# A change to a kernel

A Trainium2 kernel in Tile for eight cores. Each change is traced through the code before it is run; then its result is given, and at the end why.

## The inputs

From the reference program:

~~~python
kernel_name = 'mk_adj_ffn_d1_adj_r2_b4f3a0'
_drawn_inputs = setup_float32
def setup_float32(seed: int=0):
    np.random.seed(seed)
    _w = jnp.asarray
    def _rec_inputs():
        import jax
        import jax.numpy as jnp
        _gk = jax.random.key(0)
        x = -0.0002928 + 1 * jax.random.normal(jax.random.fold_in(_gk, 1), (3327, 256), jnp.float32)
        _a = jax.random.bernoulli(jax.random.fold_in(_gk, 2), 0.00480914, (3327, 3327))
        _af = _a.astype(jnp.float32)
        adj = _af
        return (x, adj)
    x, adj = _rec_inputs()
    def _L0_gnn_setup():
        import jax, jax.numpy as jnp
        import numpy as np
        N = 4096
        D_IN = 256
        HEADS = 8
        DPH = 256 // HEADS
        EDGE_P = 0.01
        key = jax.random.key(0)
        k1, k2, k3 = jax.random.split(key, 3)
        H = jax.random.normal(k1, (N, D_IN), dtype=jnp.float32)
        adj = (jax.random.uniform(k2, (N, N)) < EDGE_P).astype(jnp.float32)
        limit = float(np.sqrt(6.0 / (D_IN + DPH)))
        W = jax.random.uniform(k3, (HEADS, D_IN, DPH), jnp.float32, -limit, limit)
        b = jnp.zeros((HEADS, DPH), jnp.float32)
        return {'H': H, 'adj': adj, 'W': W, 'b': b}
    _L0_gnn_all = _L0_gnn_setup()
    _L0_gnn_in = {k: v for k, v in _L0_gnn_all.items() if k in ('W', 'b')}
    del _L0_gnn_all
    def _L0_ffn_setup():
        import jax, jax.numpy as jnp
        import numpy as np
        B, S, D, H, E = (4, 512, 256, 1024, 8)
        key = jax.random.key(0)
        ks = jax.random.split(key, 7)
        scale = 1.0 / np.sqrt(D)
        return {'x': jax.random.normal(ks[0], (B, S, D), dtype=jnp.float32), 'Wg': jax.random.normal(ks[1], (D, E), dtype=jnp.float32) * scale, 'bg': jnp.zeros((E,), dtype=jnp.float32), 'W1': jax.random.normal(ks[2], (E, D, H), dtype=jnp.float32) * scale, 'b1': jnp.zeros((E, H), dtype=jnp.float32), 'W2': jax.random.normal(ks[3], (E, H, D), dtype=jnp.float32) * (1.0 / np.sqrt(H)), 'b2': jnp.zeros((E, D), dtype=jnp.float32)}
    _L0_ffn_all = _L0_ffn_setup()
    _L0_ffn_in = {k: v for k, v in _L0_ffn_all.items() if k in ('Wg', 'bg', 'W1', 'b1', 'W2', 'b2')}
    del _L0_ffn_all
    return {'x': x, 'adj': adj, 'L0_gnn_W': _L0_gnn_in['W'], 'L0_gnn_b': _L0_gnn_in['b'], 'L0_ffn_Wg': _L0_ffn_in['Wg'], 'L0_ffn_bg': _L0_ffn_in['bg'], 'L0_ffn_W1': _L0_ffn_in['W1'], 'L0_ffn_b1': _L0_ffn_in['b1'], 'L0_ffn_W2': _L0_ffn_in['W2'], 'L0_ffn_b2': _L0_ffn_in['b2']}
def setup_float32(seed=0):
    import zlib
    import numpy as np
    out = dict(_drawn_inputs(seed))
    spreads = {'L0_gnn_b': (0.0, 0.403),
     'L0_ffn_bg': (0.0, 0.721),
     'L0_ffn_b1': (0.0, 0.8),
     'L0_ffn_b2': (0.0, 0.8)}
    factors = {}
    for name, (base, spread) in spreads.items():
        noise = np.random.default_rng([zlib.crc32(name.encode()), seed]).standard_normal(out[name].shape)
        drawn = base * np.exp(spread * noise) if base else spread * noise
        out[name] = jnp.asarray(drawn.astype(out[name].dtype))
    for name, factor in factors.items():
        out[name] = (out[name] * factor).astype(out[name].dtype)
    return out
def setup_inputs():
    return {k: jnp.asarray(v).astype(jnp.bfloat16) for k, v in setup_float32(0).items()}
~~~

## The kernel

This version passes the check below. Parts that the changes do not touch are left out, as marked.

~~~python
import numpy as np
import ml_dtypes
import concourse.bass as bass
import concourse.tile as tile
from concourse import mybir
from concourse.libnrt import PhysicalAddress, get_dma_mask_from_physical, logical_to_physical_core_id
F32, BF16, F16, I32 = mybir.dt.float32, mybir.dt.bfloat16, mybir.dt.float16, mybir.dt.int32
ALU = mybir.AluOpType
ACTF = mybir.ActivationFunctionType
AX = mybir.AxisListType
ET = mybir.EngineType
N, D, E, H = 3327, 256, 8, 1024
TP, NT = 104, 4
R = TP * NT
NC = 26
GROUPS = [(c, min(c + 4, NC)) for c in range(0, NC, 4)]
CAP = 64
NOV = 6
EARLY = 5
NJ = 2 * NOV
NQ = 7
NL = E // 2 + NOV
SLOTS = NQ * 2 * CAP
FAR = 4096.0
CODE = 512
EPS = 1e-5
def row_start(r):
    return r * (N - R) // 7
def input_shard_spec():
    return {}
def _consts():
    c = np.zeros((128, 128 + TP + 128 + 128 + TP), np.float32)
    c[:, :128] = np.eye(128)
    k, m = np.meshgrid(np.arange(TP), np.arange(TP), indexing="ij")
    c[:TP, 128:128 + TP] = (k < m)
    c[:, 128 + TP:256 + TP] = 1.0
    c[:, 256 + TP:384 + TP] = 1.0 / D
    c[:, 384 + TP:] = np.eye(128)[:, :TP]
    c[TP, 384 + TP:] = 1.0
    w8 = np.tile(8.0 - np.arange(E), NT)
    late = np.arange(E) >= EARLY
    jr = (np.arange(NJ)[:, None] - NOV * late[None, :]).reshape(-1)
    thr = np.tile(np.arange(1, NOV + 1) * CAP, E)
    ex = (np.arange(E)[None, :] - EARLY * (np.arange(NJ) >= NOV)[:, None]).reshape(-1)
    k64 = CODE * np.arange(E) - 2048 - (FAR + CAP * (E - 1)) - CAP * NOV * late
    f = np.concatenate([w8, jr, thr, ex, np.arange(E) != EARLY, k64])
    f = np.broadcast_to(f, (128, f.size))
    f = np.concatenate([f, np.arange(128)[:, None] + 128 * np.arange(NL)[None, :]], axis=1)
    return c.astype(ml_dtypes.bfloat16), np.ascontiguousarray(f.astype(np.float32))
def kernel(tc, ins, outs):
    nc = tc.nc
    V, S, G, PE = nc.vector, nc.scalar, nc.gpsimd, nc.tensor
    out = outs[0]
    x, adj = ins["x"], ins["adj"]
    cb, cf = _consts()
    cb_d = nc.inline_tensor(cb, name="cb")
    cf_d = nc.inline_tensor(cf, name="cf")
    with (
        tc.sbuf_pool(name="const", bufs=1) as cp,
        tc.sbuf_pool(name="big", bufs=1) as bp,
        tc.sbuf_pool(name="work", bufs=3) as wp,
        tc.psum_pool(name="pp", bufs=1) as pp,
        tc.manual_schedule(),
    ):
        cbf = cp.tile([128, cb.shape[1]], BF16, name="cbf")
# ... lines 66 to 70 left out
        xr = bp.tile([128, NC, D], BF16, name="xr")
        at = bp.tile([128, NC, R], BF16, name="at")
        def chunk_row(c):
            return 128 * c - (c >= 4)
        def load_x(c0, c1, eng=S):
            lo = chunk_row(c0)
            eng.dma_start(xr[:, c0:c1, :], x[lo:lo + (c1 - c0) * 128, :].rearrange("(c p) d -> p c d", p=128))
        def load_adj(c0, c1):
            lo = chunk_row(c0)
            nc.sync.dma_start_transpose(at[:, c0:c1, :], adj[bass.ds(start, R), lo:lo + (c1 - c0) * 128])
        xl = bp.tile([TP + 1, NT, D], BF16, name="xl")
        gw = cp.tile([128, 2, 8, 32], BF16, name="gw")
        gwf = [gw[:, k, :, :].rearrange("p h e -> p (h e)") for k in range(2)]
        br = cp.tile([82, 128], BF16, name="br")
        wg = cp.tile([128, 2, E], BF16, name="wg")
        bg = cp.tile([128, E], BF16, name="bg")
        cfs = cp.tile([128, cf.shape[1]], F32, name="cfs")
        G.dma_start(br[0:64, :], ins["L0_ffn_b1"][:, :].rearrange("e (c p) -> (e c) p", p=128))
        G.dma_start(br[64:80, :], ins["L0_ffn_b2"][:, :].rearrange("e (c p) -> (e c) p", p=128))
        G.dma_start(br[80:82, :], ins["L0_gnn_b"][:, :].rearrange("h e -> (h e)").rearrange("(c p) -> c p", p=128))
        G.dma_start(wg[:], ins["L0_ffn_Wg"][:, :].rearrange("(k p) e -> p k e", p=128))
        G.dma_start(xl[TP:TP + 1, :, :], ins["L0_gnn_b"][:, :].rearrange("h e -> (h e)").unsqueeze(0).unsqueeze(0)
                    .broadcast_to([1, NT, D]))
        G.dma_start(bg[:], ins["L0_ffn_bg"][:].unsqueeze(0).broadcast_to([128, E]))
        def load_gw(k):
            nc.sync.dma_start(gw[:, k, :, :], ins["L0_gnn_W"][:, k * 128:(k + 1) * 128, :].rearrange("h p e -> p h e"))
        w1 = [bp.tile([128, n, 2, H], BF16, name=f"w1{i}") for i, n in enumerate((EARLY, E - EARLY))]
        w2 = [bp.tile([128, n, 8, D], BF16, name=f"w2{i}") for i, n in enumerate((EARLY, E - EARLY))]
        def at_place(w, p):
            return w[p // EARLY][:, p % EARLY]
        pmi = cp.tile([1, 1], I32, name="pmi")
        def load_w(p, packed):
            e = nc.sync.snap((packed // 8 ** (7 - p)) % 8, min_val=0, max_val=7)
            nc.sync.dma_start(at_place(w1, p), ins["L0_ffn_W1"][bass.ds(e, 1)].rearrange("o (k p) h -> p (o k) h", p=128))
            nc.sync.dma_start(at_place(w2, p), ins["L0_ffn_W2"][bass.ds(e, 1)].rearrange("o (c p) d -> p (o c) d", p=128))
        load_x(0, 2, nc.sync)
        load_x(2, 4)
        load_x(4, 12)
        S.preload_act_table_set("natural_log_exp_and_others")
        pid = nc.sync.partition_id()
        start = nc.sync.snap((pid * (N - R)) // 7, min_val=0, max_val=N - R)
        load_adj(*GROUPS[0])
        load_adj(*GROUPS[1])
        nc.sync.dma_start(cbf[:], cb_d[:, :])
        load_x(*GROUPS[3], nc.sync)
        load_gw(0)
        load_gw(1)
        load_adj(*GROUPS[2])
        nc.sync.dma_start(xl[0:TP, :, :], x[bass.ds(start, R), :].rearrange("(t p) d -> p t d", t=NT))
        load_x(*GROUPS[4], nc.sync)
        load_adj(*GROUPS[3])
        load_x(*GROUPS[5], nc.sync)
        def load_rest():
            load_adj(*GROUPS[4])
            load_x(*GROUPS[6], nc.sync)
            load_adj(*GROUPS[5])
            nc.sync.dma_start(cfs[:], cf_d[:, :])
            packed = nc.values_load(pmi[0:1, 0:1], engines=(ET.SP,), min_val=0, max_val=8 ** 8 - 1)
            load_adj(*GROUPS[6])
            for p in range(E):
                load_w(p, packed)
        codes = cp.tile([128, E * CAP], F16, name="codes")
        iota = cp.tile([128, NJ * CAP], F16, name="iota")
        ident16 = cp.tile([TP, TP], F16, name="ident16")
        w8v = cfs[0:TP, 0:32].rearrange("p (t e) -> p t e", e=E)
        jrs = cfs[:, 32:128].rearrange("p (j e) -> p j e", e=E)
        thrs = cfs[:, 128:176].rearrange("p (e i) -> p e i", i=NOV)
        exs = cfs[:, 176:272].rearrange("p (j e) -> p j e", e=E)
        on8 = cfs[:, 272:280]
        k64 = cfs[:, 280:288]
        iop = cfs[:, 288:288 + NL]
        wov1 = bp.tile([128, 4, 2, H], BF16, name="wov1")
        wov2 = bp.tile([128, 4, 8, D], BF16, name="wov2")
        xn = bp.tile([128, NC, D], BF16, name="xn")
        zt = bp.tile([128, 2, R], BF16, name="zt")
        epst = cp.tile([128, 1], F32, name="epst")
        G.memset(epst[:], EPS)
        warm = cp.tile([128, 512], BF16, name="warm")
        V.memset(warm[:], 0.0)
        zrow = warm[0:1, 0:64]
        x2 = [pp.tile([TP, 2, D], F32, name=f"x2{i}") for i in range(2)]
        def misc(shape, dtype, name):
            return pp.tile(shape, dtype, name=name, tag="misc")
        wps = misc([128, 512], F32, "wps")
        for _ in range(15):
            PE.matmul(wps[:], lhsT=warm[:, 0:128], rhs=warm[:], start=True, stop=True)
        def rstd_of(var, n, p, tag):
            r = wp.tile([p, n], F32, name="rstd", tag=tag)
            S.activation(r[:], var, ACTF.Ln, bias=epst[0:p, :])
            S.activation(r[:], r[:], ACTF.Exp, scale=-0.5)
            return r
        NE = ["AVGA", "VAGA"] + ["AAGV"] * 4 + ["VA"]
        def stats(g, prev):
            c0, c1 = GROUPS[g]
            n = c1 - c0
            st = wp.tile([128, n, 6], F32, name="st", tag="st")
            mv = wp.tile([128, n, 2], F32, name="mv", tag="mv")
            for i in range(n):
                V.bn_stats(st[:, i, :], xr[:, c0 + i, :])
                if i == 1 and prev is not None:
                    minus(*prev)
                if g >= 2:
                    next(steps, None)
            for i in range(n):
                V.bn_aggr(mv[:, i, :], st[:, i, :])
                if g >= 2:
                    next(steps, None)
            return mv
        def scales(g, mv):
            n = GROUPS[g][1] - GROUPS[g][0]
            rstd = rstd_of(mv[:, :, 1], n, 128, "rstd")
            nmr = wp.tile([128, n], F32, name="nmr", tag="nmr")
            return mv, rstd, nmr
        def minus(mv, rstd, nmr):
            V.scalar_tensor_tensor(nmr[:], mv[:, :, 0], -1.0, rstd[:], op0=ALU.mult, op1=ALU.mult)
        def norm(g, sts):
            mv, rstd, nmr = sts
            c0, c1 = GROUPS[g]
            for c in range(c0, c1):
                i = c - c0
                m = NE[g][i]
                if m == "A":
                    S.activation(xn[:, c, :], xr[:, c, :], ACTF.Identity,
                                 bias=nmr[:, i:i + 1], scale=rstd[:, i:i + 1])
                else:
                    (V if m == "V" else G).tensor_scalar(
                        xn[:, c, :], xr[:, c, :], mv[:, i, 0:1], rstd[:, i:i + 1],
                        op0=ALU.subtract, op1=ALU.mult)
                if c == 4:
                    V.memset(xn[0:1, c, :], 0.0)
        nbc = cp.tile([128, E, 10], F32, name="nbc")
        nbp = cp.tile([128, E, 10], F32, name="nbp")
        bp8 = cp.tile([128, 4, 10, E], F32, name="bp8")
        gbc = cp.tile([128, 2], F32, name="gbc")
        ia = cp.tile([128, E, E], F32, name="ia")
        ib = cp.tile([128, E, E], F32, name="ib")
        G.iota(ia[:], [[1, E], [0, E]], base=0, channel_multiplier=0, allow_small_or_imprecise_dtypes=True)
        G.iota(ib[:], [[0, E], [1, E]], base=0, channel_multiplier=0, allow_small_or_imprecise_dtypes=True)
        r0 = cp.tile([128, E, E], F32, name="r0")
        r1 = cp.tile([128, E, E], F32, name="r1")
        place = cp.tile([128, E], F32, name="place")
        op8 = cp.tile([128, E, E], F32, name="op8")
        crow = cp.tile([1, NT * E], BF16, name="crow")
        lrow = cp.tile([128, E], F32, name="lrow")
        eights = cp.tile([1, E], F32, name="eights")
        G.memset(eights[:], 8.0)
        xlt = bp.tile([128, 2, R], BF16, name="xlt")
        wgh = cp.tile([128, 2, 2, E], BF16, name="wgh")
        gh = cp.tile([128, 2, 2, E], BF16, name="gh")
        with (
            tc.psum_pool(name="ptr", bufs=2) as ptr,
            tc.psum_pool(name="pz", bufs=1) as pz,
        ):
            zps = [pz.tile([128, R], F32, name=f"zps{k}") for k in range(2)]
            def mac(c):
                for k in range(2):
                    PE.matmul(zps[k][:], lhsT=xn[:, c, k * 128:(k + 1) * 128], rhs=at[:, c, :],
                              start=(c == 0), stop=(c == NC - 1))
            def split(dst, src):
                V.tensor_copy(dst[:, 0, :, :], src)
                V.tensor_tensor(dst[:, 1, :, :], src, dst[:, 0, :, :], op=ALU.subtract)
            pr = {}
            def prep_a():
                pr["cm"] = misc([128, 128], BF16, "cmpb")
                PE.transpose(pr["cm"][:, 0:82], br[:], ident[0:82, 0:82])
                pr["wtp"] = ptr.tile([128, 2, D], BF16, name="wtp", tag="tr")
                for a in range(2):
                    for k in range(2):
                        PE.transpose(pr["wtp"][:, a, k * 128:(k + 1) * 128], gwf[k][:, a * 128:(a + 1) * 128], ident)
            def prep_b():
                pb = pr["cm"]
                V.tensor_scalar(nbc[:, :, 0:8], pb[:, 0:64].rearrange("p (e c) -> p e c", c=8),
                                -1.0, None, op0=ALU.mult)
                V.tensor_scalar(nbc[:, :, 8:10], pb[:, 64:80].rearrange("p (e c) -> p e c", c=2),
                                -1.0, None, op0=ALU.mult)
                V.tensor_copy(gbc[:], pb[:, 80:82])
                pr["wt"] = cp.tile([128, 2, D], BF16, name="wt")
                S.copy(pr["wt"][:], pr["wtp"][:])
            def places():
                b1 = bg[:].unsqueeze(1).broadcast_to([128, E, E])
                b0 = bg[:].unsqueeze(2).broadcast_to([128, E, E])
                r2 = cp.tile([128, E, E], F32, name="r2")
                pm = cp.tile([1, E, E], F32, name="pm")
                pr1 = cp.tile([1, E], F32, name="pr1")
                pr2 = cp.tile([1, E], F32, name="pr2")
# ... lines 256 to 270 left out
            def biases(h):
                G.tensor_tensor(bp8[:], op8[:, 4 * h:4 * h + 4].unsqueeze(2).broadcast_to([128, 4, 10, E]),
                                nbc[:].rearrange("p e c -> p c e").unsqueeze(1).broadcast_to([128, 4, 10, E]), op=ALU.mult)
            def biases2(h):
                V.tensor_reduce(nbp[:, 4 * h:4 * h + 4, :], bp8[:], axis=AX.X, op=ALU.add)
            def prep_c():
                pr["cm"] = misc([128, E], F32, "cm")
                for k in range(2):
                    PE.matmul(pr["cm"][:], lhsT=onesd, rhs=wg[:, k, :], start=(k == 0), stop=(k == 1))
                pr["xl"] = ptr.tile([128, 2, R], BF16, name="xltp", tag="tr")
                for k in range(2):
                    for t in range(NT):
                        PE.transpose(pr["xl"][:, k, t * TP:(t + 1) * TP], xl[0:TP, t, k * 128:(k + 1) * 128],
                                     ident[0:TP, 0:TP])
            def prep_d():
                wgc = cp.tile([128, 2, E], F32, name="wgc")
                V.tensor_tensor(wgc[:], wg[:], pr["cm"][:].unsqueeze(1).broadcast_to([128, 2, E]), op=ALU.subtract)
                split(wgh, wgc[:])
                for k in range(2):
                    S.activation(xlt[:, k, :], pr["xl"][:, k, :], ACTF.Identity, bias=gbc[:, k:k + 1])
            def prep_e():
                gp = misc([128, 2, E], F32, "gp")
                wt = pr["wt"]
                for k in range(2):
                    for a in range(2):
                        for h in range(2):
                            PE.matmul(gp[:, k, :], lhsT=wt[:, a, k * 128:(k + 1) * 128], rhs=wgh[:, h, a, :],
                                      start=(a == 0 and h == 0), stop=(a == 1 and h == 1))
                pr["gp"] = gp
            def prep_f():
                gs = cp.tile([128, 2, E], F32, name="gs")
                V.tensor_copy(gs[:], pr["gp"][:])
                split(gh, gs[:])
            def prep_x2():
                for i in range(2):
                    PE.matmul(x2[i][:].rearrange("p t d -> p (t d)"), lhsT=ident1,
                              rhs=xl[:, 2 * i:2 * i + 2, :].rearrange("p t d -> p (t d)"), start=True, stop=False)
            def prep_lg():
                lg = misc([TP, NT, 2, E], F32, "lg")
                PE.matmul(lg[:].rearrange("p t h e -> p (t h e)"), lhsT=ones[0:1, 0:TP], rhs=zrow,
                          start=True, stop=False)
                for t in range(NT):
                    for k in range(2):
                        PE.matmul(lg[:, t, :, :], lhsT=xlt[:, k, t * TP:(t + 1) * TP], rhs=wgh[:, :, k, :],
                                  start=False, stop=False)
                return lg
            steps = places()
            sts = {}
            NG = len(GROUPS)
# ... lines 320 to 354 left out
            HR = R // 2
# ... lines 356 to 358 left out
        G.iota(codes[:], [[CODE, E], [1, CAP]], base=-2048, channel_multiplier=0, allow_small_or_imprecise_dtypes=True)
        G.iota(iota[:], [[1, NJ * CAP]], base=E * CAP, channel_multiplier=0, allow_small_or_imprecise_dtypes=True)
        G.tensor_copy(ident16[:], ident[0:TP, 0:TP])
        xn2 = bp.tile([TP, NT, D], BF16, name="xn2")
        P = bp.tile([TP, NT, SLOTS], BF16, name="P")
        PT = bp.tile([128, NQ, R], BF16, name="PT")
        slB = bp.tile([128, R], F16, name="slB")
        xs = bp.tile([128, NQ, 2, 128], BF16, name="xs")
        yb = bp.tile([128, NQ, D], BF16, name="yb")
        with (
            tc.psum_pool(name="ph", bufs=2) as ph,
            tc.psum_pool(name="p1", bufs=1) as p1,
        ):
            def misc2(shape, dtype, name):
                return p1.tile(shape, dtype, name=name, tag="yt")
            st2 = cp.tile([TP, NT, 6], F32, name="st2")
            mv2 = cp.tile([TP, NT, 2], F32, name="mv2")
# ... lines 376 to 383 left out
            def dummies(n):
                d = ph.tile([128, 512], F32, name="dmy", tag="hp")
                for _ in range(n):
                    PE.matmul(d[:], lhsT=warm[:, 0:128], rhs=warm[:], start=True, stop=True)
# ... lines 388 to 393 left out
            ls = cp.tile([TP, NT, E], F32, name="ls")
            V.tensor_copy(ls[:], lg[:, :, 0, :])
            for t in range(NT):
                V.bn_aggr(mv2[:, t, :], st2[:, t, :])
            V.tensor_tensor(ls[:], ls[:], lg[:, :, 1, :], op=ALU.add)
            rstd2 = rstd_of(mv2[:, :, 1], NT, TP, "rstd2")
            l = cp.tile([TP, NT, E], F32, name="l")
            V.tensor_tensor(l[:], ls[:], rstd2[:].unsqueeze(2).broadcast_to([TP, NT, E]), op=ALU.mult)
            nmr2 = cp.tile([TP, NT], F32, name="nmr2")
            V.tensor_tensor(l[:], l[:], bg[0:TP, :].unsqueeze(1).broadcast_to([TP, NT, E]), op=ALU.add)
            V.scalar_tensor_tensor(nmr2[:], mv2[:, :, 0], -1.0, rstd2[:], op0=ALU.mult, op1=ALU.mult)
            mx = cp.tile([TP, NT], F32, name="mx")
            V.tensor_reduce(mx[:], l[:], axis=AX.X, op=ALU.max)
            def xn2_of(t):
                S.activation(xn2[:, t, :], x2[t // 2][:, t % 2, :], ACTF.Identity,
                             bias=nmr2[:, t:t + 1], scale=rstd2[:, t:t + 1])
            xn2_of(0)
            xn2_of(1)
            def bct(a, p=TP):
                return a.unsqueeze(2).broadcast_to([p, NT, E])
            oh = cp.tile([TP, NT, E], F32, name="oh")
            ohb = cp.tile([TP, NT, E], BF16, name="ohb")
            fi = cp.tile([TP, NT], F32, name="fi")
            V.tensor_tensor(oh[:], l[:], bct(mx[:]), op=ALU.is_equal)
            V.tensor_tensor(oh[:], oh[:], w8v, op=ALU.mult)
            V.tensor_reduce(fi[:], oh[:], axis=AX.X, op=ALU.max)
            V.tensor_tensor(ohb[:], w8v, bct(fi[:]), op=ALU.is_equal)
            PE.matmul(cnt[0:TP, 0, :], lhsT=tri, rhs=ohb[:].rearrange("p t e -> p (t e)"), start=False, stop=False)
# ... lines 422 to 426 left out
            dl = cp.tile([TP, NT, E], F32, name="dl")
            V.tensor_tensor(dl[:], l[:], bct(mx[:]), op=ALU.subtract)
            S.activation(dl[:], dl[:], ACTF.Exp)
            xn2_of(2)
            xn2_of(3)
            se = cp.tile([TP, NT], F32, name="se")
            sc16 = cp.tile([TP, NT], F16, name="sc16")
            scs = cp.tile([128, NQ], F32, name="scs")
            rs = cp.tile([TP, NT, E], F32, name="rs")
            rr = cp.tile([TP, NT], F32, name="rr")
            V.tensor_tensor(rs[:], rk, ohb[:], op=ALU.mult)
            V.tensor_reduce(rr[:], rs[:], axis=AX.X, op=ALU.add)
            um = cp.tile([TP, NT], F32, name="um")
            slo = cp.tile([TP, NT], F32, name="slo")
            M = E * CAP
            def one_hots(lo, hi):
                for t in range(NT):
                    V.tensor_scalar(P[:, t, lo:hi], codes[0:TP, lo:hi], rr[:, t:t + 1], None, op0=ALU.is_equal)
            one_hots(0, 128)
            V.tensor_reduce(se[:], dl[:], axis=AX.X, op=ALU.add)
            with nc.allow_low_precision(reason="score in fp16"):
                V.reciprocal(sc16[:], se[:])
            ge = cp.tile([128, E, NOV], F32, name="ge")
            ke = cp.tile([128, E], F32, name="ke")
            ki = cp.tile([128, E], F32, name="ki")
            kx = cp.tile([128, E], F32, name="kx")
            kp = cp.tile([128, E], F32, name="kp")
            kb = cp.tile([TP, E], F32, name="kb")
            ct = cp.tile([128, E], F32, name="ct")
            lm = cp.tile([TP, NT, E], F32, name="lm")
            lim = cp.tile([TP, NT], F32, name="lim")
            shi = cp.tile([TP, NT], F32, name="shi")
            sl16 = cp.tile([TP, NT], F16, name="sl16")
            a0 = cp.tile([128, NJ, E], F32, name="a0")
            a1 = cp.tile([128, NJ, E], F32, name="a1")
            bov = cp.tile([128, 6, 10], F32, name="bov")
            bpr = bp8
            exf = cp.tile([1, NJ + 3], F32, name="exf")
            exi = cp.tile([1, NJ + 3], I32, name="exi")
            def bj(a):
                return a.unsqueeze(1).broadcast_to([128, NJ, E])
            def block_biases(js, ks):
                n = len(js)
                G.tensor_tensor(bpr[:, 0:n], a0[:, js[0]:js[0] + n].unsqueeze(2).broadcast_to([128, n, 10, E]),
                                nbp[:].rearrange("p e c -> p c e").unsqueeze(1).broadcast_to([128, n, 10, E]),
                                op=ALU.mult)
                return lambda: V.tensor_reduce(bov[:, ks[0]:ks[0] + n], bpr[:, 0:n], axis=AX.X, op=ALU.add)
            def late_one_hots(q, j):
                lo = q * 128
                for t in range(NT):
                    yield V.tensor_scalar(P[:, t, lo:lo + 128], iota[0:TP, j * CAP:j * CAP + 128], shi[:, t:t + 1], None,
                                          op0=ALU.is_equal)
            def last_tables():
                V.tensor_tensor(r0[:], op8[:], cnt[:, 1, 0:E].unsqueeze(1).broadcast_to([128, E, E]), op=ALU.mult)
                yield V.tensor_tensor(lm[:], ohb[:], lrow[0:TP, :].unsqueeze(1).broadcast_to([TP, NT, E]), op=ALU.mult)
                V.tensor_reduce(ct[:], r0[:], axis=AX.X, op=ALU.add)
                yield V.tensor_reduce(lim[:], lm[:], axis=AX.X, op=ALU.add)
                V.tensor_tensor(ge[:], ct[:].unsqueeze(2).broadcast_to([128, E, NOV]), thrs, op=ALU.is_gt)
                yield V.tensor_tensor(um[:], rr[:], lim[:], op=ALU.is_ge)
                V.tensor_reduce(ke[:], ge[:], axis=AX.X, op=ALU.add)
                yield V.scalar_tensor_tensor(slo[:], lim[:], -0.875, rr[:], op0=ALU.mult, op1=ALU.add)
                V.tensor_tensor_scan(ki[:], on8, ke[:], 0.0, op0=ALU.mult, op1=ALU.add)
                yield V.tensor_scalar(slo[:], slo[:], 312.0, None, op0=ALU.add)
                V.tensor_tensor(kx[:], ki[:], ke[:], op=ALU.subtract)
                yield V.tensor_tensor(a1[:], jrs, bj(ki[:]), op=ALU.is_ge)
                V.tensor_tensor(a0[:], jrs, bj(kx[:]), op=ALU.is_ge)
                yield V.scalar_tensor_tensor(kp[:], kx[:], float(CAP), k64, op0=ALU.mult, op1=ALU.subtract)
                V.tensor_tensor(a0[:], a0[:], a1[:], op=ALU.subtract)
                yield V.tensor_tensor(r1[0:TP], op8[0:TP].rearrange("p a e -> p e a"),
                                      kp[0:TP, :].unsqueeze(1).broadcast_to([TP, E, E]), op=ALU.mult)
                bias = block_biases(range(4), range(4))
                V.tensor_tensor(a1[0:1], a0[0:1], exs[0:1], op=ALU.mult)
                V.tensor_scalar(exf[:, NJ + 2:NJ + 3], ki[0:1, EARLY - 1:EARLY], -4.0, 0.0, op0=ALU.add, op1=ALU.max)
                V.tensor_copy(exf[:, NJ:NJ + 1], ki[0:1, EARLY - 1:EARLY])
                yield V.tensor_reduce(kb[:], r1[0:TP], axis=AX.X, op=ALU.add)
                V.tensor_reduce(exf[:, 0:NJ], a1[0:1], axis=AX.X, op=ALU.add)
                V.tensor_copy(exf[:, NJ + 1:NJ + 2], ki[0:1, E - 1:E])
                V.tensor_tensor(exf[:, NJ + 2:NJ + 3], exf[:, NJ + 2:NJ + 3], ki[0:1, E - 1:E], op=ALU.add)
                yield V.tensor_tensor(rs[:], ohb[:], kb[:].unsqueeze(1).broadcast_to([TP, NT, E]), op=ALU.mult)
                V.tensor_copy(exi[:], exf[:])
                yield V.tensor_reduce(shi[:], rs[:], axis=AX.X, op=ALU.add)
                V.scalar_tensor_tensor(slo[:], um[:], FAR, slo[:], op0=ALU.mult, op1=ALU.add)
                yield V.tensor_tensor(shi[:], shi[:], rr[:], op=ALU.add)
                yield V.scalar_tensor_tensor(shi[:], um[:], -FAR, shi[:], op0=ALU.mult, op1=ALU.add)
                V.tensor_tensor(sl16[:], slo[:], shi[:], op=ALU.min)
                yield from late_one_hots(4, 0)
                yield bias()
                broadcast_slots()
                yield from late_one_hots(5, 2)
                for q in (0, 1, 2, 4, 3, 5):
                    yield unsort_table(q, q)
            def broadcast_slots():
                sp = misc2([128, R], F32, "sp")
                for t in range(NT):
                    PE.matmul(sp[:, t * TP:(t + 1) * TP], lhsT=sl16[:, t:t + 1].broadcast_to([TP, 128]),
                              rhs=ident16[:], start=True, stop=True)
                S.copy(slB[:], sp[:])
            def unsort_table(q, ql):
                V.tensor_scalar(PT[:, q, :], slB[:], iop[:, ql:ql + 1], None, op0=ALU.is_equal)
            held = {}
            TILES = {
                "xp": lambda: p1.tile([128, 2 * 128 + 1], F32, name="xp", tag="xp"),
                "hp0": lambda: ph.tile([128, 8, CAP], F32, name="hp", tag="hp"),
                "hp1": lambda: ph.tile([128, 8, CAP], F32, name="hp", tag="hp"),
                "ht0": lambda: wp.tile([128, 8, CAP + 1], BF16, name="ht", tag="ht"),
                "ht1": lambda: wp.tile([128, 8, CAP + 1], BF16, name="ht", tag="ht"),
                "yp0": lambda: p1.tile([128, 2, CAP + 1], F32, name="yp", tag="yp"),
                "yp1": lambda: misc([128, 2, CAP + 1], F32, "yp1"),
                "ysq": lambda: wp.tile([128, 2, 128], BF16, name="ysq", tag="ysq"),
                "c1": lambda: wp.tile([128, 2], F32, name="c1", tag="c1"),
                "yt": lambda: p1.tile([128, D], BF16, name="yt", tag="yt"),
            }
            def tile_of(key):
                return held[key] if held else TILES[key]()
            def sort_first():
                xpa = p1.tile([128, 128], F32, name="xpa", tag="xp")
                xpb = p1.tile([128, 128], F32, name="xpb", tag="yp")
                for k, xp in enumerate((xpa, xpb)):
                    for t in range(NT):
                        PE.matmul(xp[:], lhsT=xn2[:, t, k * 128:(k + 1) * 128], rhs=P[:, t, 0:128],
                                  start=(t == 0), stop=(t == NT - 1))
                    (S.copy if k == 0 else V.tensor_copy)(xs[:, 0, k, :], xp[:])
                one_hots(128, 256)
                one_hots(256, M)
            def counts():
                for t in range(NT):
                    PE.matmul(cnt[:, 1, 0:E], lhsT=ones[0:TP, :], rhs=ohb[:, t, :], start=(t == 0), stop=(t == NT - 1))
            def scores(q, dst):
                for t in range(NT):
                    PE.matmul(dst, lhsT=P[:, t, q * 128:(q + 1) * 128], rhs=sc16[:, t:t + 1],
                              start=(t == 0), stop=(t == NT - 1))
            def sort(q):
                xp = tile_of("xp")
                for k in range(2):
                    for t in range(NT):
                        PE.matmul(xp[:, k * 128:(k + 1) * 128], lhsT=xn2[:, t, k * 128:(k + 1) * 128],
                                  rhs=P[:, t, q * 128:(q + 1) * 128], start=(t == 0), stop=(t == NT - 1))
                scores(q, xp[:, 256:257])
                S.copy(xs[:, q, :, :].rearrange("p k s -> p (k s)"), xp[:, 0:256])
                S.copy(scs[:, q:q + 1], xp[:, 256:257])
            def stage1(k, ex, lst):
                V.tensor_copy(wov1[:, k % 4, :, :], w1[lst][:, bass.ds(ex, 1)].rearrange("p o k h -> p (o k) h"))
            def stage2(k, ex, lst):
                (V if k % 2 == 0 else G).tensor_copy(
                    wov2[:, k % 4, :, :], w2[lst][:, bass.ds(ex, 1)].rearrange("p o c d -> p (o c) d"))
            def main_block(p):
                return p // 2, p % 2, at_place(w1, p), at_place(w2, p), nbp[:, p, :]
            def late_block(k):
                return 4 + k // 2, k % 2, wov1[:, k % 4], wov2[:, k % 4], bov[:, k, :]
            hts, yss = {}, {}
            def ffn1(blk, first=False):
                q, i, w1e, _, nb = blk
                hp = tile_of(f"hp{i}")
                ht = tile_of(f"ht{i}")
                hts[q, i] = ht
                for k, c in ([(k, c) for k in range(2) for c in range(8)] if first else
                             [(k, c) for c in range(8) for k in range(2)]):
                    PE.matmul(hp[:, c, :], lhsT=w1e[:, k, c * 128:(c + 1) * 128],
                              rhs=xs[:, q, k, i * CAP:(i + 1) * CAP],
                              start=(k == 0 and (c == 0 or not first)), stop=(k == 1 and (c == 7 or not first)))
                G.tensor_scalar(ht[:, :, CAP], nb[:, 0:8], -1.0, None, op0=ALU.mult)
                V.tensor_tensor(ht[:, :, 0:CAP], hp[:], nb[:, 0:8].unsqueeze(2).broadcast_to([128, 8, CAP]),
                                op=ALU.max)
            def ffn2(blk, quick=False):
                q, i, _, w2e, nb = blk
                ht = hts.pop((q, i))
                yp = tile_of(f"yp{i}")
                for d in range(2):
                    for c in range(8):
                        PE.matmul(yp[:, d, :], lhsT=w2e[:, c, d * 128:(d + 1) * 128], rhs=ht[:, c, :],
                                  start=(c == 0), stop=(c == 7))
                if i == 0:
                    yss[q] = tile_of("ysq")
                if quick:
                    for d in range(2):
                        V.tensor_scalar(yss[q][:, d, i * CAP:(i + 1) * CAP], yp[:, d, 0:CAP], yp[:, d, CAP:CAP + 1],
                                        nb[:, 8 + d:9 + d], op0=ALU.add, op1=ALU.subtract)
                    return
                c1 = tile_of("c1")
                V.tensor_tensor(c1[:], yp[:, :, CAP], nb[:, 8:10], op=ALU.subtract)
                for d in range(2):
                    S.activation(yss[q][:, d, i * CAP:(i + 1) * CAP], yp[:, d, 0:CAP], ACTF.Identity,
                                 bias=c1[:, d:d + 1])
            def back(q, quick=False):
                ysq = yss.pop(q)
                yt = tile_of("yt")
                for d in range(2):
                    PE.transpose(yt[:, d * 128:(d + 1) * 128], ysq[:, d, :], ident)
                if quick:
                    S.activation(yb[:, q, 0:128], yt[:, 0:128], ACTF.Copy, scale=scs[:, q:q + 1])
                    V.tensor_scalar(yb[:, q, 128:256], yt[:, 128:256], scs[:, q:q + 1], None, op0=ALU.mult)
                else:
                    S.activation(yb[:, q, :], yt[:], ACTF.Copy, scale=scs[:, q:q + 1])
            def unsort(q, stop=False):
                for t in range(NT):
                    PE.matmul(x2[t // 2][:, t % 2, :], lhsT=PT[:, q, t * TP:(t + 1) * TP], rhs=yb[:, q, :],
                              start=False, stop=(stop and t % 2 == 1), skip_group_check=True)
            WHY = "a sum over the places of one-hot row times place number"
            def late_pair(lst, j):
                _, ex = nc.values_load_multi_w_load_instructions(
                    exi[0:1, lst * NOV + j:lst * NOV + j + 2], engines=(ET.DVE, ET.Pool), min_val=0,
                    max_val=(EARLY, E - EARLY)[lst] - 1, skip_runtime_bounds_check_because=WHY)
                for i in range(2):
                    stage1(4 + i, ex[i], lst)
                    stage2(4 + i, ex[i], lst)
                jj = lst * NOV + j
                bias = block_biases(range(jj, jj + 2), range(4, 6))
                bias()
                for _ in late_one_hots(6, jj):
                    pass
                unsort_table(6, 4 + jj // 2)
                sort(6)
                ffn1(late_block(4))
                ffn1(late_block(5))
                ffn2(late_block(4))
                ffn2(late_block(5))
                back(6)
                unsort(6)
            ORDER = [main_block(p) for p in range(6)] + [late_block(0), late_block(1), main_block(6),
                                                         late_block(2), late_block(3), main_block(7)]
            SORT = {0: 1, 2: 2, 4: 3, 5: 4, 7: 5}
            BACK = {3: 0, 5: 1, 7: 2, 9: 4}
            UNSORT = {7: 0, 8: 1, 9: 2, 11: 4}
            FILL = [1, 4, 4, 5, 5, 4, 3] + [1] * 8
            sort_first()
            fill = last_tables()
            ALLE = (ET.PE, ET.DVE, ET.Activation, ET.Pool)
            for n, blk in enumerate(ORDER):
                ffn1(blk, first=(n == 0))
                if n == 0:
                    counts()
                    sp0 = p1.tile([128, 1], F32, name="sp0", tag="yp")
                    scores(0, sp0[:])
                    S.copy(scs[:, 0:1], sp0[:])
                if n == 4:
                    _, exa = nc.values_load_multi_w_load_instructions(
                        exi[0:1, 0:4], engines=(ET.DVE, ET.Pool), min_val=0, max_val=EARLY - 1,
                        skip_runtime_bounds_check_because=WHY)
                    extra = nc.values_load(exi[0:1, NJ + 2:NJ + 3], engines=ALLE, min_val=0, max_val=2 * NOV)
                if n in SORT:
                    sort(SORT[n])
                if n >= 1:
                    ffn2(ORDER[n - 1])
                for _ in range(FILL[n]):
                    next(fill, None)
                if n in (5, 8):
                    k = 0 if n == 5 else 2
                    for kk in (k, k + 1):
                        stage1(kk, exa[kk], 0)
                    for kk in (k + 1, k):
                        stage2(kk, exa[kk], 0)
                if n in BACK:
                    back(BACK[n])
                if n in UNSORT:
# ... lines 681 to 684 left out
            ffn2(ORDER[-1], quick=True)
            unsort(5)
            held.update({key: make() for key, make in TILES.items()})
            with tc.If(extra > 0):
                na = nc.values_load(exi[0:1, NJ:NJ + 1], engines=ALLE, min_val=0, max_val=NOV)
                nb = nc.values_load(exi[0:1, NJ + 1:NJ + 2], engines=ALLE, min_val=0, max_val=NOV)
                with tc.If(na > 4):
                    late_pair(0, 4)
                for j in (0, 2, 4):
                    with tc.If(nb > j):
                        late_pair(1, j)
            held.clear()
            back(3, quick=True)
            unsort(3, stop=True)
            fin = bp.tile([TP, NT * D], BF16, name="fin")
            S.copy(fin[:, 0:2 * D], x2[0][:].rearrange("p t d -> p (t d)"))
            V.tensor_copy(fin[:, 2 * D:], x2[1][:].rearrange("p t d -> p (t d)"))
        every = bp.tile([TP, 7, NT * D], BF16, name="every")
        def store(r, src):
            nc.sync.dma_start(out[row_start(r):row_start(r) + R, :].rearrange("(t p) d -> p t d", t=NT),
                              src.rearrange("p (t d) -> p t d", t=NT))
        with tc.collective(replica_groups=[list(range(8))], shared_outs=[every[:]], sems=8) as cc:
            for arm in tc.SwitchCoreId([ET.Pool, ET.SP], n=256):
                rank = arm.logical % 8
                phys = [logical_to_physical_core_id(arm.logical - rank + r, arm.node_id_4) for r in range(8)]
# ... lines 710 to 721 left out
~~~

## The check

Each version is built for the chip and then run in the instruction-level simulator with its race detector on. The run must end, and the outputs must be finite and agree with the reference within bounds. A version can fail by a data race, a semaphore race, a deadlock, NaN or inf, wrong values, a read of memory that it has not written, or a refusal by the build. The simulator fills memory that was never written with NaN and refuses most reads of bytes that still belong to an earlier tile. Tile gives a tile its slot at its first write; tiles of one tag take their slots in the order in which the code first writes them, while other ready work may be reordered; a deadlock over slots is found when the kernel is built.

## Change 1, to the kernel above

~~~diff
--- before.py
+++ after.py
@@ -17,9 +17,9 @@
 CAP = 64
 NOV = 6
 EARLY = 5
-NJ = 2 * NOV
+NJ = NOV + 4
 NQ = 7
-NL = E // 2 + NOV
+NL = (E + NJ) // 2
 SLOTS = NQ * 2 * CAP
 FAR = 4096.0
 CODE = 512
@@ -38,11 +38,10 @@
     c[:, 384 + TP:] = np.eye(128)[:, :TP]
     c[TP, 384 + TP:] = 1.0
     w8 = np.tile(8.0 - np.arange(E), NT)
-    late = np.arange(E) >= EARLY
-    jr = (np.arange(NJ)[:, None] - NOV * late[None, :]).reshape(-1)
+    jr = np.repeat(np.arange(NJ), E)
     thr = np.tile(np.arange(1, NOV + 1) * CAP, E)
-    ex = (np.arange(E)[None, :] - EARLY * (np.arange(NJ) >= NOV)[:, None]).reshape(-1)
-    k64 = CODE * np.arange(E) - 2048 - (FAR + CAP * (E - 1)) - CAP * NOV * late
+    ex = np.tile(np.arange(E), NJ)
+    k64 = CODE * np.arange(E) - 2048 - (FAR + CAP * (E - 1))
     f = np.concatenate([w8, jr, thr, ex, np.arange(E) != EARLY, k64])
     f = np.broadcast_to(f, (128, f.size))
     f = np.concatenate([f, np.arange(128)[:, None] + 128 * np.arange(NL)[None, :]], axis=1)
@@ -94,15 +93,13 @@
         G.dma_start(bg[:], ins["L0_ffn_bg"][:].unsqueeze(0).broadcast_to([128, E]))
         def load_gw(k):
             nc.sync.dma_start(gw[:, k, :, :], ins["L0_gnn_W"][:, k * 128:(k + 1) * 128, :].rearrange("h p e -> p h e"))
-        w1 = [bp.tile([128, n, 2, H], BF16, name=f"w1{i}") for i, n in enumerate((EARLY, E - EARLY))]
-        w2 = [bp.tile([128, n, 8, D], BF16, name=f"w2{i}") for i, n in enumerate((EARLY, E - EARLY))]
-        def at_place(w, p):
-            return w[p // EARLY][:, p % EARLY]
+        w1 = bp.tile([128, E, 2, H], BF16, name="w1")
+        w2 = bp.tile([128, E, 8, D], BF16, name="w2")
         pmi = cp.tile([1, 1], I32, name="pmi")
         def load_w(p, packed):
             e = nc.sync.snap((packed // 8 ** (7 - p)) % 8, min_val=0, max_val=7)
-            nc.sync.dma_start(at_place(w1, p), ins["L0_ffn_W1"][bass.ds(e, 1)].rearrange("o (k p) h -> p (o k) h", p=128))
-            nc.sync.dma_start(at_place(w2, p), ins["L0_ffn_W2"][bass.ds(e, 1)].rearrange("o (c p) d -> p (o c) d", p=128))
+            nc.sync.dma_start(w1[:, p], ins["L0_ffn_W1"][bass.ds(e, 1)].rearrange("o (k p) h -> p (o k) h", p=128))
+            nc.sync.dma_start(w2[:, p], ins["L0_ffn_W2"][bass.ds(e, 1)].rearrange("o (c p) d -> p (o c) d", p=128))
         load_x(0, 2, nc.sync)
         load_x(2, 4)
         load_x(4, 12)
@@ -133,12 +130,14 @@
         iota = cp.tile([128, NJ * CAP], F16, name="iota")
         ident16 = cp.tile([TP, TP], F16, name="ident16")
         w8v = cfs[0:TP, 0:32].rearrange("p (t e) -> p t e", e=E)
-        jrs = cfs[:, 32:128].rearrange("p (j e) -> p j e", e=E)
-        thrs = cfs[:, 128:176].rearrange("p (e i) -> p e i", i=NOV)
-        exs = cfs[:, 176:272].rearrange("p (j e) -> p j e", e=E)
-        on8 = cfs[:, 272:280]
-        k64 = cfs[:, 280:288]
-        iop = cfs[:, 288:288 + NL]
+        jrs = cfs[:, 32:32 + NJ * E].rearrange("p (j e) -> p j e", e=E)
+        cfr = cfs[:, 32 + NJ * E:]
+        thrs = cfr[:, 0:48].rearrange("p (e i) -> p e i", i=NOV)
+        exs = cfr[:, 48:48 + NJ * E].rearrange("p (j e) -> p j e", e=E)
+        cfr = cfr[:, 48 + NJ * E:]
+        on8 = cfr[:, 0:8]
+        k64 = cfr[:, 8:16]
+        iop = cfr[:, 16:16 + NL]
         wov1 = bp.tile([128, 4, 2, H], BF16, name="wov1")
         wov2 = bp.tile([128, 4, 8, D], BF16, name="wov2")
         xn = bp.tile([128, NC, D], BF16, name="xn")
@@ -461,8 +460,9 @@
             a1 = cp.tile([128, NJ, E], F32, name="a1")
             bov = cp.tile([128, 6, 10], F32, name="bov")
             bpr = bp8
-            exf = cp.tile([1, NJ + 3], F32, name="exf")
-            exi = cp.tile([1, NJ + 3], I32, name="exi")
+            m4 = cp.tile([128, 1], F32, name="m4")
+            exf = cp.tile([1, NJ], F32, name="exf")
+            exi = cp.tile([1, NJ + 1], I32, name="exi")
             def bj(a):
                 return a.unsqueeze(1).broadcast_to([128, NJ, E])
             def block_biases(js, ks):
@@ -487,7 +487,9 @@
                 yield V.scalar_tensor_tensor(slo[:], lim[:], -0.875, rr[:], op0=ALU.mult, op1=ALU.add)
                 V.tensor_tensor_scan(ki[:], on8, ke[:], 0.0, op0=ALU.mult, op1=ALU.add)
                 yield V.tensor_scalar(slo[:], slo[:], 312.0, None, op0=ALU.add)
-                V.tensor_tensor(kx[:], ki[:], ke[:], op=ALU.subtract)
+                yield V.tensor_scalar(m4[:], ki[:, EARLY - 1:EARLY], 4.0, None, op0=ALU.max)
+                yield V.tensor_scalar(ki[:, EARLY:E], ki[:, EARLY:E], m4[:, 0:1], None, op0=ALU.add)
+                yield V.tensor_tensor(kx[:], ki[:], ke[:], op=ALU.subtract)
                 yield V.tensor_tensor(a1[:], jrs, bj(ki[:]), op=ALU.is_ge)
                 V.tensor_tensor(a0[:], jrs, bj(kx[:]), op=ALU.is_ge)
                 yield V.scalar_tensor_tensor(kp[:], kx[:], float(CAP), k64, op0=ALU.mult, op1=ALU.subtract)
@@ -496,14 +498,11 @@
                                       kp[0:TP, :].unsqueeze(1).broadcast_to([TP, E, E]), op=ALU.mult)
                 bias = block_biases(range(4), range(4))
                 V.tensor_tensor(a1[0:1], a0[0:1], exs[0:1], op=ALU.mult)
-                V.tensor_scalar(exf[:, NJ + 2:NJ + 3], ki[0:1, EARLY - 1:EARLY], -4.0, 0.0, op0=ALU.add, op1=ALU.max)
-                V.tensor_copy(exf[:, NJ:NJ + 1], ki[0:1, EARLY - 1:EARLY])
+                V.tensor_copy(exi[:, NJ:NJ + 1], ki[0:1, E - 1:E])
                 yield V.tensor_reduce(kb[:], r1[0:TP], axis=AX.X, op=ALU.add)
-                V.tensor_reduce(exf[:, 0:NJ], a1[0:1], axis=AX.X, op=ALU.add)
-                V.tensor_copy(exf[:, NJ + 1:NJ + 2], ki[0:1, E - 1:E])
-                V.tensor_tensor(exf[:, NJ + 2:NJ + 3], exf[:, NJ + 2:NJ + 3], ki[0:1, E - 1:E], op=ALU.add)
+                V.tensor_reduce(exf[:], a1[0:1], axis=AX.X, op=ALU.add)
                 yield V.tensor_tensor(rs[:], ohb[:], kb[:].unsqueeze(1).broadcast_to([TP, NT, E]), op=ALU.mult)
-                V.tensor_copy(exi[:], exf[:])
+                V.tensor_copy(exi[:, 0:NJ], exf[:])
                 yield V.tensor_reduce(shi[:], rs[:], axis=AX.X, op=ALU.add)
                 V.scalar_tensor_tensor(slo[:], um[:], FAR, slo[:], op0=ALU.mult, op1=ALU.add)
                 yield V.tensor_tensor(shi[:], shi[:], rr[:], op=ALU.add)
@@ -564,13 +563,14 @@
                 scores(q, xp[:, 256:257])
                 S.copy(xs[:, q, :, :].rearrange("p k s -> p (k s)"), xp[:, 0:256])
                 S.copy(scs[:, q:q + 1], xp[:, 256:257])
-            def stage1(k, ex, lst):
-                V.tensor_copy(wov1[:, k % 4, :, :], w1[lst][:, bass.ds(ex, 1)].rearrange("p o k h -> p (o k) h"))
-            def stage2(k, ex, lst):
+            def stage1(k, ex, places=E):
+                V.tensor_copy(wov1[:, k % 4, :, :],
+                              w1[:, 0:places][:, bass.ds(ex, 1)].rearrange("p o k h -> p (o k) h"))
+            def stage2(k, ex, places=E):
                 (V if k % 2 == 0 else G).tensor_copy(
-                    wov2[:, k % 4, :, :], w2[lst][:, bass.ds(ex, 1)].rearrange("p o c d -> p (o c) d"))
+                    wov2[:, k % 4, :, :], w2[:, 0:places][:, bass.ds(ex, 1)].rearrange("p o c d -> p (o c) d"))
             def main_block(p):
-                return p // 2, p % 2, at_place(w1, p), at_place(w2, p), nbp[:, p, :]
+                return p // 2, p % 2, w1[:, p], w2[:, p], nbp[:, p, :]
             def late_block(k):
                 return 4 + k // 2, k % 2, wov1[:, k % 4], wov2[:, k % 4], bov[:, k, :]
             hts, yss = {}, {}
@@ -622,19 +622,18 @@
                     PE.matmul(x2[t // 2][:, t % 2, :], lhsT=PT[:, q, t * TP:(t + 1) * TP], rhs=yb[:, q, :],
                               start=False, stop=(stop and t % 2 == 1), skip_group_check=True)
             WHY = "a sum over the places of one-hot row times place number"
-            def late_pair(lst, j):
+            def late_pair(j):
                 _, ex = nc.values_load_multi_w_load_instructions(
-                    exi[0:1, lst * NOV + j:lst * NOV + j + 2], engines=(ET.DVE, ET.Pool), min_val=0,
-                    max_val=(EARLY, E - EARLY)[lst] - 1, skip_runtime_bounds_check_because=WHY)
+                    exi[0:1, j:j + 2], engines=(ET.DVE, ET.Pool), min_val=0, max_val=E - 1,
+                    skip_runtime_bounds_check_because=WHY)
                 for i in range(2):
-                    stage1(4 + i, ex[i], lst)
-                    stage2(4 + i, ex[i], lst)
-                jj = lst * NOV + j
-                bias = block_biases(range(jj, jj + 2), range(4, 6))
+                    stage1(4 + i, ex[i])
+                    stage2(4 + i, ex[i])
+                bias = block_biases(range(j, j + 2), range(4, 6))
                 bias()
-                for _ in late_one_hots(6, jj):
+                for _ in late_one_hots(6, j):
                     pass
-                unsort_table(6, 4 + jj // 2)
+                unsort_table(6, 4 + j // 2)
                 sort(6)
                 ffn1(late_block(4))
                 ffn1(late_block(5))
@@ -662,7 +661,7 @@
                     _, exa = nc.values_load_multi_w_load_instructions(
                         exi[0:1, 0:4], engines=(ET.DVE, ET.Pool), min_val=0, max_val=EARLY - 1,
                         skip_runtime_bounds_check_because=WHY)
-                    extra = nc.values_load(exi[0:1, NJ + 2:NJ + 3], engines=ALLE, min_val=0, max_val=2 * NOV)
+                    extra = nc.values_load(exi[0:1, NJ:NJ + 1], engines=ALLE, min_val=0, max_val=NJ)
                 if n in SORT:
                     sort(SORT[n])
                 if n >= 1:
@@ -672,9 +671,9 @@
                 if n in (5, 8):
                     k = 0 if n == 5 else 2
                     for kk in (k, k + 1):
-                        stage1(kk, exa[kk], 0)
+                        stage1(kk, exa[kk], EARLY)
                     for kk in (k + 1, k):
-                        stage2(kk, exa[kk], 0)
+                        stage2(kk, exa[kk], EARLY)
                 if n in BACK:
                     back(BACK[n])
                 if n in UNSORT:
@@ -685,14 +684,9 @@
             ffn2(ORDER[-1], quick=True)
             unsort(5)
             held.update({key: make() for key, make in TILES.items()})
-            with tc.If(extra > 0):
-                na = nc.values_load(exi[0:1, NJ:NJ + 1], engines=ALLE, min_val=0, max_val=NOV)
-                nb = nc.values_load(exi[0:1, NJ + 1:NJ + 2], engines=ALLE, min_val=0, max_val=NOV)
-                with tc.If(na > 4):
-                    late_pair(0, 4)
-                for j in (0, 2, 4):
-                    with tc.If(nb > j):
-                        late_pair(1, j)
+            for j in (4, 6, 8):
+                with tc.If(extra > j):
+                    late_pair(j)
             held.clear()
             back(3, quick=True)
             unsort(3, stop=True)
~~~

### Trace

1. Hunks in the diff's order.
   - Constants: `NJ` goes from 12 to 10, `NL` from 10 to 9.
   - `_consts`: `jr`, `ex` and `k64` lose the late-list offset.
   - Weights: `w1`/`w2` become one tile each, and `load_w` writes `w1[:, p]` and `w2[:, p]`.
   - Views into `cfs` are recut.
   - New tile `m4` [128,1]; `exf` becomes [1,10] and `exi` [1,11].
   - `last_tables`: two new ops form a joint `ki`, and `kx` now yields. The count goes straight into `exi[:, NJ]`.
   - `stage1`/`stage2` take `places`; `main_block` indexes the joint tiles.
   - `late_pair(j)` uses one numbering.
   - `extra` reads `exi[0:1, NJ:NJ+1]`; the calls in the loop pass `EARLY`; the tail has three `tc.If` blocks with j = 4, 6, 8.

2. Can ten places hold every extra block? A core has R = 416 tokens and CAP = 64. An expert with k extra blocks holds at least 64k+1 tokens, so the k add up to at most 6. The joint end is max(early, 4) + late, which is largest at early 0, late 6: 10 = NJ. `max_val=NJ` holds, and the tail pairs 4–5, 6–7, 8–9 cover places up to 9.

3. Constant columns: 32 + 80 (`jr`) + 48 (`thr`) + 80 (`ex`) + 8 + 8 + 9 = 265. Views: `jrs` 32:112, `thrs` 112:160, `exs` 160:240, `on8` 240:248, `k64` 248:256, `iop` 256:265. These match the order of the `np.concatenate`.

4. Numbering. `on8` is 0 at e = 5, so the scan restarts there and gives ki[5] = ke[5]. Adding m4 = max(ki[4], 4) makes kx[5] = m4. For an overflow token, `shi` is 64·kx − k64 + rr − FAR = 64·kx + 448 + rank; at rank 64 that is 512 + 64·kx. `iota` has base E*CAP = 512, so the values agree without the old late term. Places between ki[4] and 4 have a zero row in `a0`, hence place number 0 and zero bias, which is in range.
   The new adds take `m4[:, 0:1]`, a legal [P,1] fp32 scalar. `ki` and `m4` start at partition 0, and the in-place add covers the same columns.

5. Ends of the ranges. `late_pair(8)` reads `iota` columns 512:640 of 640 and `iop` column 4+4 = 8 of 9. `a0[:, 8:10]` is within 10. `exi[0:1, 8:10]` is within 11. In the loop, `exa` reads `exi[0:1, 0:4]`; places 0–3 belong to early experts or are empty, so `max_val=EARLY - 1` is honest.

6. Joint weight tiles. Bytes per partition are unchanged: 8·2·1024·2 + 8·8·256·2 in total, before and after. The staging reads in the loop take `w1[:, 0:5][:, ds(ex,1)]`, written by `load_w` for p 0–4. The loads precede the staging in the text, and the language's tracking orders the read behind them. A coarser dependency would only delay the copies.

7. The generator `fill` is consumed by count, and the diff adds three yields (`m4`, `ki`, `kx`, the last formerly without one). Does each consumer still come after its producer?
   Old yields: 1 lm, 2 lim, 3 um, 4 slo, 5 slo, 6 a1, 7 kp, 8 r1, 9 kb, 10 rs, 11 shi, 12 shi, 13 shi, 14–17 `late_one_hots(4, 0)`, 18 bias, 19–22 `late_one_hots(5, 2)`, 23–28 tables.
   New yields: 1–5 as before, 6 m4, 7 ki, 8 kx, 9 a1, 10 kp, 11 r1, 12 kb, 13 rs, 14–16 shi, 17–20 `late_one_hots(4, 0)`, 21 bias, 22–25 `late_one_hots(5, 2)`, 26–31 tables.
   `FILL = [1, 4, 4, 5, 5, 4, 3] + [1] * 8` is not altered. Running totals after n = 0, 1, 2, 3, 4, 5, 6, 7: 1, 5, 9, 14, 19, 23, 26, 27.

8. `exi` first. At n == 4 the load of `exi[0:1, 0:4]` precedes that trip's fills, with 14 yields done. `V.tensor_copy(exi[:, 0:NJ], exf[:])` stands between yields 13 and 14, so it has just been issued. The count copy to `exi[:, NJ:NJ+1]` stands before yield 12. Both writes precede their reads in program order.

9. `sort(4)` next. `SORT` has 5: 4, and inside a trip `if n in SORT: sort(SORT[n])` comes before `for _ in range(FILL[n]): next(fill, None)`. So `sort(4)` is traced at n = 5 with 19 yields done.
   Old: yields 14–17 had written all four t of `P[:, t, 512:640]`.
   New: yields 17, 18, 19 have written t = 0, 1, 2. The write for t = 3 is yield 20, the first `next` after `sort(4)`.
   `sort(4)` issues `PE.matmul(xp[:, k * 128:(k + 1) * 128], ... rhs=P[:, t, q * 128:(q + 1) * 128]` for t in 0..3, and `scores(4, ...)` takes `lhsT=P[:, 3, 512:640]`.

10. Does any earlier line write `P[:, 3, 512:640]`? `one_hots(0, 128)`, `(128, 256)` and `(256, M)` stop at M = 512. `late_one_hots(5, 2)` writes 640:768, and `late_one_hots(6, j)` writes 768:896 in the tail. P is one tile of pool `big` with `bufs=1`, and no printed memset covers it. `with ... tc.manual_schedule()` is in force, and the dependency rule orders accesses by program order, so the later write for t = 3 waits for the read rather than preceding it. Lines 681–684 are left out; they begin under `if n in UNSORT`, whose first key is 7, so a drain of `fill` there likely comes after n = 5.

11. Consequence: the matmul takes 128 columns on 104 partitions that hold the simulator's NaN fill. If that read were let through, the product would make `xp`, `xs[:, 4]` and `scs[:, 4]` NaN on every core, since the trip is unconditional.

12. Remaining consumers. `sort(5)` at n = 7 needs yield 25 and 26 are done. Block `late_block(0)` at n = 6 needs `bov` (yield 21), with 23 done. `unsort(0)` at n = 7 needs yield 26, and by then 27 are done. At n = 8, `unsort(1)` needs 27 of 28; at n = 9, `unsort(2)` needs 28 of 29; at n = 11, `unsort(4)` needs 29 of 31. `unsort(5)` after the loop needs 31, and 31 are done. Only the read in step 9 overtakes its write.

13. Weighing: places, columns, ranges and weights close. The shift by three yields leaves `sort(4)` one yield short of its last one-hot block, on every schedule and every input. The forecast is a read of never-written bytes of `P`; NaN on the way is the second way the same fault might be reported.

Verdict before the run: it reads memory that it has not written, or goes out of bounds (chance of passing: 4 in 100).

### Result

The version read memory that it had not written, or went out of bounds.

~~~text
concourse.bass_interp.WorkerFailure: Worker process crashed during simulation: 1 (exit code 1), 2 (exit code 1), 3 (exit code 1), 4 (exit code 1), 5 (exit code 1), 6 (exit code 1), 7 (exit code 1), 8 (exit code 1)
Worker 1 raised RuntimeError: Attempt to read data for sbuf tensor P_496 (id: 79) accessed memory that's uninitialized
(The other workers' errors are in this exception's `raised`, and on stderr.)
~~~

## Trying a fix

Step 9 found this fault. The message's `P_496` is tile `P`: `sort(4)` at n = 5 reads `P[:, 3, 512:640]` after 19 yields, and yield 20 writes it. The repair can restore the one-hots' place in the count. Unyielding the `m4`, `ki` and `kx` ops does so for every consumer, without touching `FILL`.

~~~diff
--- before.py
+++ after.py
@@ -488,7 +488,7 @@
                 V.tensor_tensor_scan(ki[:], on8, ke[:], 0.0, op0=ALU.mult, op1=ALU.add)
                 yield V.tensor_scalar(slo[:], slo[:], 312.0, None, op0=ALU.add)
-                yield V.tensor_scalar(m4[:], ki[:, EARLY - 1:EARLY], 4.0, None, op0=ALU.max)
-                yield V.tensor_scalar(ki[:, EARLY:E], ki[:, EARLY:E], m4[:, 0:1], None, op0=ALU.add)
-                yield V.tensor_tensor(kx[:], ki[:], ke[:], op=ALU.subtract)
+                V.tensor_scalar(m4[:], ki[:, EARLY - 1:EARLY], 4.0, None, op0=ALU.max)
+                V.tensor_scalar(ki[:, EARLY:E], ki[:, EARLY:E], m4[:, 0:1], None, op0=ALU.add)
+                V.tensor_tensor(kx[:], ki[:], ke[:], op=ALU.subtract)
                 yield V.tensor_tensor(a1[:], jrs, bj(ki[:]), op=ALU.is_ge)
                 V.tensor_tensor(a0[:], jrs, bj(kx[:]), op=ALU.is_ge)
~~~

The generator again has 28 yields, and the four writes of `late_one_hots(4, 0)` are yields 14 to 17, before `sort(4)` at 19. The `m4`, `ki` and `kx` ops keep their order, so the values stay those of the joint list, and no space is added. The first fault may hide another in the three separate `tc.If` blocks, which share the `held` tiles. The printed ranges close, so passing is likely. Chance of passing: 87 in 100.

The patched version passed the check.

The run confirms that the change holds once the generator's count is restored; the patched version was not run on a chip. The patch cures the fault and keeps the joint list. It gives up only the three new pauses, so the `m4`, `ki`, `kx` and `a1` ops come in one `next`. Larger early entries in `FILL` would be another place to mend. Whether these inputs enter the three `tc.If` blocks is not shown.

## Why change 1 failed

The rule that decides the case is program order: a tracked read waits for writes issued before it, and a write issued later cannot supply it. It comes from the code's own issue order and from the message. Before the change, the last of the four one-hot writes was yield 17, and `FILL` had taken 19 yields by `sort(4)`. That margin of two alone put all four writes ahead of the read, and three more yields used it up. A chip would be harmed: by the code, the read comes ahead of its write on every run. Leftover bytes would stand in for one-hots in `xs[:, 4]` and `scs[:, 4]`, and `unsort(4)` adds the result into `x2`. That is not run.

The trace in hindsight. The forecast was right. Step 9 decided it. Step 10 rested partly on left-out lines: it could cite only "no printed memset" for `P`, and it inferred what lines 681–684 could do. The message settles that doubt, since the bytes were uninitialized. The patched version passes with the joint numbering, the column cuts and the joint weight tiles of steps 2 to 6 unchanged, which bears them out for what this check's inputs reach. Whether those inputs fill the places up to 9 is not shown.

To carry over. When a change adds or removes a `yield` in a generator that is advanced by a fixed table of counts, recount the running totals and compare them with each consumer, noting whether the consumer stands before or after that trip's `next`.
